# A change to a kernel

A Trainium2 kernel in Tile. Each change is traced through the code before it is run; then its result is given, and at the end why.

## The inputs

From the reference program:

~~~python
kernel_name = 'mk_gnn_resnorm_d1_gnn_r16_466f2a'
~~~

The reference program's inputs, by name, type and shape:

~~~text
x: float32 [3125, 128]
src: int32 [100000]
dst: int32 [100000]
edge_type_5: int32 [100000]
L0_gnn_W_Q: float32 [5, 8, 128, 16]
L0_gnn_W_K: float32 [5, 8, 128, 16]
L0_gnn_W_V: float32 [5, 8, 128, 16]
L0_gnn_attn_bias: float32 [5, 8]
L0_gnn_out_proj_w: float32 [128, 128]
L0_gnn_out_proj_b: float32 [128]
L0_gnn_ln_gamma: float32 [128]
L0_gnn_ln_beta: float32 [128]
~~~

## The kernel

This version passes the check below. Parts that the changes do not touch are left out, as marked.

~~~python
from contextlib import ExitStack
import concourse.bass as bass
import concourse.tile as tile
from concourse import mybir
from concourse._compat import with_exitstack
from concourse.masks import make_identity
F32 = mybir.dt.float32
BF16 = mybir.dt.bfloat16
I32 = mybir.dt.int32
AF = mybir.ActivationFunctionType
ALU = mybir.AluOpType
AX = mybir.AxisListType
PSUM = bass.MemoryType.PSUM
DRAM = bass.MemoryType.DRAM
P = 128
# ... lines 16 to 18 left out
R = 5
HEADS = 8
HD = 16
H = 128
E = 100000
# ... lines 24 to 29 left out
J = 34
# ... lines 31 to 34 left out
GE = 512
T = GE // P
NGR = -(-E // GE)
HG = 99
HR = NGR - HG
G3 = 3
STEPS = [NGR % G3] + [G3] * (NGR // G3)
NST = len(STEPS)
G0 = [sum(STEPS[:k]) for k in range(NST + 1)]
AT = [(k, i) for k in range(NST) for i in range(STEPS[k])]
WN = 25
WR = WN * R
RH = 3
QN = 8
QR = QN * R
NTILE = -(-E // P)
LANES = R * HEADS
L3 = G3 * LANES
SEG = 64
WIDE = GE + 2 * SEG
MW = WIDE + 1
PADS = GE - SEG - (E - (NGR - 1) * GE) + (2 * HG - NGR) * (GE - SEG)
PW = H + HEADS
FAR = 4000
KVB = 4
# ... lines 60 to 67 stand in the diff
SHUT = -(2.0 ** 126)
@with_exitstack
def gnn_kernel(
    ctx: ExitStack,
    tc: tile.TileContext,
    x: bass.AP,
    src: bass.AP,
    dst: bass.AP,
    edge_type: bass.AP,
    w_q: bass.AP,
    w_k: bass.AP,
    w_v: bass.AP,
    attn_bias: bass.AP,
    out_w: bass.AP,
    out_b: bass.AP,
    gamma: bass.AP,
    beta: bass.AP,
    out: bass.AP,
):
# ... lines 87 to 89 left out
    with tc.manual_schedule():
        windowed_path(
            tc, n_bad_i, x, src, dst, edge_type, w_q, w_k, w_v, attn_bias, out_w, out_b,
# ... lines 93 to 95 left out
    with tc.If(n_bad > 0):
        general_path(
            tc, x, src, dst, edge_type, w_q, w_k, w_v, attn_bias, out_w, out_b, gamma, beta, out
        )
assert G0[-1] == NGR
def slack(b):
    n = min(P * b, N)
    e = E * n / N
    return int(5.0 * max(e * (1 - e / E), 0.0) ** 0.5) + 16 if 0 < n < N else 0
def full_at(b):
    last = P * E // N * (b + 1) + slack(b + 1)
    return -(-min(E, last) // GE) - 1 if b < NT - 1 else NGR - 1
def tiles_of(g):
    return -(-min(GE, E - g * GE) // P)
def block_of(g):
    return min(
        b for b in range(NT)
        if b == NT - 1 or P * E // N * (b + 1) - slack(b + 1) >= min(E, (g + 1) * GE)
    )
def windowed_path(
    tc, n_bad_i, x, src, dst, edge_type, w_q, w_k, w_v, attn_bias, out_w, out_b, gamma, beta, out
):
    nc = tc.nc
    ctx = ExitStack()
    const = ctx.enter_context(tc.tile_pool(name="const", bufs=1))
# ... lines 121 to 123 left out
    key_d = dram.tile([NGR, GE], BF16, name="key_d")
    msk_d = dram.tile([NGR, MW], BF16, name="msk_d")
    def keep(name, shape, dt=F32):
        return const.tile(shape, dt, name=name)
    idx = keep("idx", [P, T, NGR], I32)
    nkey = keep("nkey", [P, T, NGR])
    over = keep("over", [P, NGR, R])
    shut = keep("shut", [P, R, NT0], BF16)
    first = keep("first", [1, NGR], I32)
    first15 = keep("first15", [1, NGR * T], I32)
# ... lines 134 to 140 left out
    wq = keep("wq", [P, R, H])
    wkv = keep("wkv", [P, R, 2, H])
    xg = keep("xg", [P, EARLY, H])
    xi = keep("xi", [P, EARLY], I32)
    nkx = keep("nkx", [P, EARLY])
    def kv_tile(name, n):
        pool = ctx.enter_context(tc.tile_pool(name=f"pool_{name}", bufs=1))
        return pool.tile([P, n * T * G3, KVW], F32, name=name)
    early = kv_tile("kv_early", KVA)
    ahead = ctx.enter_context(tc.tile_pool(name="ahead", bufs=1))
    pre = ExitStack()
    load = pre.enter_context(tc.tile_pool(name="load", bufs=1))
    pps = pre.enter_context(tc.tile_pool(name="pps", bufs=1, space=PSUM))
    work = pre.enter_context(tc.tile_pool(name="work", bufs=2))
# ... lines 155 to 162 stand in the diff
    xn = keep("xn", [P, NT, H])
    nc.vector.memset(xn[:, NT - 1, :], 0.0)
    fr = load.tile([1, NGR * T], I32, name="fr")
    nc.vector.memset(fr[:, NTILE:], 0)
# ... lines 167 to 178 stand in the diff
        )
    def load_weights(queue, t, a):
        rows = a.rearrange("r k h d -> (r k) (h d)")
        for p0, p1 in ((0, 32), (32, R * HEADS)):
            queue.dma_start(t[p0:p1, :], rows[p0:p1])
    load_weights(nc.scalar, wn[: R * HEADS, :], w_k)
    load_weights(nc.sync, wn[R * HEADS :, :], w_v)
    load_x(0, 2)
    load_x(2, 4, nc.scalar)
    def load_rows(name, a, pad):
        t = load.tile([HG, 2, GE], I32, name=name)
        nc.vector.memset(t[:, 1, :], pad)
        nc.sync.dma_start(t[:, 0, :], a[: HG * GE].rearrange("(g i) -> g i", i=GE))
        nc.sync.dma_start(
# ... lines 193 to 199 stand in the diff
    mid = SEG + 1
    dst_w = load.tile([HG, 2, mid + GE + SEG], I32, name="dst_w")
    nc.vector.memset(dst_w[:, 1, :], FAR)
    nc.vector.memset(dst_w[:, 0, :mid], -1)
    def rows_of(first, n):
        return bass.AP(
            tensor=dst.tensor, offset=dst.offset + first * GE - mid, ap=[[GE, n], [1, mid + GE + SEG]]
# ... lines 207 to 217 stand in the diff
    dst_r = dst_w[:, :, mid : mid + GE]
    load_x(4, 8)
# ... lines 220 to 239 stand in the diff
        nc.gpsimd.iota(
            t, pattern=pattern, base=base, channel_multiplier=mult,
            allow_small_or_imprecise_dtypes=True,
        )
        return t
    row_of = iota("row_of", [[0, 1]], 1, mult=1)
    wide_at = iota("wide_at", [[1, R * P]], R * P)
    row_at = wide_at[:, :P]
    five = iota("five", [[R, WN]], WN, mult=-1, pool=load)
    relf = iota("relf", [[1, R]], R, pool=load)
    nrel = iota("nrel", [[-1, R]], R, pool=load)
    lane = iota("lane", [[LANES, G3], [HEADS, R], [1, HEADS]], L3, mult=-1, pool=load)
    eps_t = keep("eps_t", [P, 1])
# ... lines 253 to 258 left out
    lo = load.tile([1, NGR], F32, name="lo")
    hi = load.tile([1, NGR], F32, name="hi")
    def lowest(i):
        if i == 0:
            nc.vector.memset(lo, 0.0)
        for b in range(i, NT - 1, 4):
            a, e = (full_at(b + j) + 1 if b + j < NT - 1 else NGR for j in range(2))
            if a < e:
                nc.vector.memset(lo[:, a:e], float(P * (b + 1)))
    def highest(i):
        for b in range(i, NT, 4):
            mine = [g for g in range(NGR) if block_of(g) == b]
            if mine:
                nc.vector.memset(hi[:, mine[0] : mine[-1] + 1], float(P * (b + 1) - 1))
# ... lines 273 to 293 stand in the diff
        xT = work.tile([P, P], F32, name="xT", bufs=6)
        (nc.vector.tensor_copy if b == 0 else nc.scalar.copy)(xT, tp)
        return xT
    xT = {b: turn(b) for b in range(2)}
    kv_to = wkv.rearrange("h r s (k d) -> h s r k d", d=HD)
    q_to = wq.rearrange("h r (k d) -> h r k d", d=HD)
    for n, d0 in enumerate(range(0, HD, 4)):
        wp = pps.tile([P, 4, 2, R, HEADS], F32, name="wp", tag="pr", bufs=4)
        for d in range(4):
            nc.tensor.transpose(
                wp[:, d].rearrange("h s r k -> h (s r k)"), wn[:, d0 + d :: HD],
                ident[: 2 * R * HEADS, : 2 * R * HEADS],
            )
        for s in range(2):
            (nc.scalar.copy if n % 2 else nc.vector.tensor_copy)(
                kv_to[:, s, :, :, d0 : d0 + 4], wp[:, :, s].rearrange("h d r k -> h r k d")
            )
    held = {}
# ... lines 312 to 314 left out
    def query_weights(d0):
        wnq = held["wnq"]
        wp = pps.tile([P, 8, R, HEADS], F32, name="wpq", tag="wp", bufs=2)
        for d in range(8):
            nc.tensor.transpose(
                wp[:, d].rearrange("h r k -> h (r k)"), wnq[:, d0 + d :: HD],
                ident[: R * HEADS, : R * HEADS],
            )
        nc.scalar.copy(q_to[:, :, :, d0 : d0 + 8], wp.rearrange("h d r k -> h r k d"))
    frf = load.tile([1, NGR], F32, name="frf")
    gap = load.tile([P, NGR], F32, name="gap")
    def begins():
        nc.vector.tensor_copy(frf, fr[:, ::T])
        nc.vector.tensor_copy(first, fr[:, ::T])
        nc.vector.tensor_scalar_mul(first15, fr, float(R * 3))
        fp = pps.tile([P, NGR], F32, name="fp", tag="tr", bufs=2)
        nc.tensor.matmul(fp, ones[0:1, :], frf, start=True, stop=True)
        firsts = load.tile([P, NGR], F32, name="firsts")
        nc.vector.tensor_copy(firsts, fp)
        nc.vector.memset(gap[:, 0:1], 0.0)
        nc.vector.tensor_tensor(
            gap[:, 1:], firsts[:, 1:], firsts[:, : NGR - 1], op=ALU.subtract
        )
    def spills():
        nc.vector.scalar_tensor_tensor(
            gap[:, 1:], gap[:, 1:], float(R), nkey[:, T - 1, : NGR - 1],
            op0=ALU.mult, op1=ALU.add,
        )
        nc.vector.tensor_tensor(
            over,
            gap[:, :, None].to_broadcast([P, NGR, R]),
            nrel[:, None, :].to_broadcast([P, NGR, R]),
            op=ALU.is_equal,
# ... lines 348 to 353 left out
    def weights_b():
        for i in range(G3):
# ... lines 356 to 361 left out
    def project_weights():
        nc.vector.tensor_scalar(floor, floor, -4.0, NEG4, op0=ALU.mult, op1=ALU.add)
        nc.vector.tensor_tensor(lift, lift, beta_t[0:1, :], op=ALU.subtract)
        op_ = pps.tile([P, P], F32, name="op_", tag="tr", bufs=2)
        nc.tensor.transpose(op_, ow, ident)
        nc.scalar.copy(out_wT, op_)
    row_in = keep("row_in", [P, 1])
    gather_heads = keep("gather_heads", [P, G3, HEADS])
    def lanes():
        third = load.tile([P, 2], I32, name="third")
        nc.vector.tensor_scalar_mul(third[:, 0:1], row_of, 171.0)
        nc.vector.tensor_scalar(
            third[:, 1:2], third[:, 0:1], 9, None, op0=ALU.arith_shift_right
        )
        nc.vector.tensor_copy(row_in, third[:, 1:2])
        nc.vector.tensor_scalar(rsum, five, 0.0, None, op0=ALU.is_le)
        nc.vector.scalar_tensor_tensor(
            rsum, five, -float(R), rsum, op0=ALU.is_gt, op1=ALU.mult
        )
        nc.vector.tensor_scalar(lane, lane, 0.0, None, op0=ALU.is_equal)
        nc.vector.tensor_reduce(
            gather_heads, lane.rearrange("p (i r k) -> p i k r", r=R, k=HEADS), AX.X, ALU.add
# ... lines 384 to 390 stand in the diff
            pr = pps.tile([P, 4, H], F32, name="pr", tag="pr", bufs=4)
            nc.tensor.matmul(
                pr[:, : c1 - c0, :], xT, wf[:, c0:c1, :], start=True, stop=True
            )
            if n != 1:
                nc.scalar.copy(kvs[:, c0:c1, :], pr[:, : c1 - c0, :])
            else:
                nc.vector.tensor_copy(kvs[:, c0:c1, :], pr[:, : c1 - c0, :])
            done = (c0, c1) if b == NT - 1 else (0, c1)
            if b == NT - 1 or c1 == 2 * R:
                nc.sync.dma_start(
                    rows[:, done[0] * H : done[1] * H],
                    kvs[:n_, done[0] : done[1]].rearrange("p s h -> p (s h)"),
                )
    kvrow = load.tile([HG, 2, GE], F32, name="kvrow")
    keyr = load.tile([HG, 2, GE], F32, name="keyr")
    near = load.tile([HG, 2, T], F32, name="near")
    typr = load.tile([HG, 2, GE], F32, name="typr")
    def keys_a():
# ... lines 410 to 412 left out
        for s in range(2):
            nc.vector.tensor_scalar(
                keyr[:, s, :], dst_r[:, s, :], basef[:, s : s + 1], float(R),
                op0=ALU.subtract, op1=ALU.mult,
# ... lines 417 to 422 left out
    def keys_b():
        nc.vector.tensor_tensor(keyr, keyr, typ_r, op=ALU.add)
        keyb = load.tile([HG, 2, GE], BF16, name="keyb")
        nc.vector.tensor_tensor(
# ... lines 427 to 429 left out
            op=ALU.subtract,
        )
        to_rows(key_d, keyb)
    def keys_c():
        nc.vector.scalar_tensor_tensor(
            kvrow.rearrange("g s i -> g (s i)"), src_r.rearrange("g s i -> g (s i)"), float(R),
            typ_r.rearrange("g s i -> g (s i)"), op0=ALU.mult, op1=ALU.add,
# ... lines 437 to 447 left out
    def along(a, s, put):
        ep = pps.tile([P, T, HG], F32, name="ep", tag="wp", bufs=2)
        for t in range(T):
            nc.tensor.transpose(ep[:, t, :], a[:, s, t * P : (t + 1) * P], ident[:HG, :HG])
# ... lines 452 to 457 left out
    def turn_types(s):
        ep = pps.tile([P, HG, T], F32, name="et", tag="wp", bufs=2)
        for t in range(T):
            nc.tensor.transpose(ep[:, :, t], typr[:, s, t * P : (t + 1) * P], ident[:HG, :HG])
        return ep
    def put_typ(ep, s, r):
        n = HR if s else HG
        nc.vector.tensor_scalar(
            shut[:, r, s * HG * T : (s * HG + n) * T],
            ep[:, :n].rearrange("p g t -> p (g t)"), float(r), SHUT,
            op0=ALU.not_equal, op1=ALU.mult,
        )
    srt = load.tile([HG, 2, GE], BF16, name="srt")
    def sorted_rows():
        nc.vector.tensor_tensor(
            srt[:, :, : GE - 1], dst_r[:, :, : GE - 1], dst_r[:, :, 1:], op=ALU.is_gt
        )
    def count_rows():
        nc.vector.tensor_reduce(vio[:HG, 0:1], srt[:, :, : GE - 1], AX.XY, ALU.add)
    def short_rows():
        nc.vector.tensor_tensor(
            srt[:, :, : GE - SEG], dst_r[:, :, : GE - SEG], dst_r[:, :, SEG:], op=ALU.is_equal
        )
    def count_short():
        nc.vector.tensor_reduce(vio[:HG, 1:2], srt[:, :, : GE - SEG], AX.XY, ALU.add)
    lrf = load.tile([1, 2, NGR], F32, name="lrf")
    def wide_ends():
        nc.vector.tensor_copy(lrf[:, 0, :], lr)
        nc.vector.tensor_tensor(lrf[:, 1, :], lrf[:, 0, :], frf, op=ALU.subtract)
        nc.vector.tensor_scalar(
            lrf[:, 1, :], lrf[:, 1, :], float(WN - 1), None, op0=ALU.is_gt, op1=ALU.add,
# ... lines 489 to 494 left out
    def sorted_ends():
        counted(3, lrf[:, 0, : NGR - 1], frf[:, 1:], ALU.is_gt)
# ... lines 497 to 500 left out
    def short_tiles():
        spans = load.tile([HG, 2, T], F32, name="spans")
        nc.vector.tensor_tensor(
            spans, dst_r[:, :, P - 1 :: P], dst_r[:, :, ::P], op=ALU.subtract
        )
        nc.vector.tensor_scalar(
            spans, spans, float(QN - 1), None, op0=ALU.is_gt, op1=ALU.add,
# ... lines 508 to 510 left out
        nc.vector.tensor_tensor(
            last, lr[:, NGR - 1 :], fr[:, NTILE - 1 : NTILE], op=ALU.subtract
        )
        nc.vector.tensor_scalar(
            vio[0:1, 7:8], last, float(QN - 1), None, op0=ALU.is_gt
        )
    def checks():
        vp = pps.tile([P, 8], F32, name="vp", tag="tr", bufs=2)
        nc.tensor.matmul(vp, ones, vio, start=True, stop=True)
        nc.vector.tensor_reduce(vio[:, 0:1], vp, AX.X, ALU.add)
        nc.vector.tensor_scalar_add(n_bad_i, vio[0:1, 0:1], -float(PADS + 1))
    typ_ep = {}
    def types(s, rs):
        def run():
            if s not in typ_ep:
                typ_ep[s] = turn_types(s)
            for r in rs:
                put_typ(typ_ep[s], s, r)
        return run
    def late_x():
# ... lines 531 to 537 stand in the diff
        4: [late_x, lambda: highest(0), lambda: highest(1)],
        5: [lanes],
        6: [weights_b, lambda: highest(2), lambda: highest(3)],
        7: [keys_a],
        8: [keys_c],
        9: [lambda: along(kvrow, 0, put_idx)],
        10: [lambda: along(kvrow, 1, put_idx), begins],
        11: [keys_b],
        12: [sorted_rows, short_tiles],
        13: [masks_a],
        14: [masks_b, wide_ends],
        15: [count_rows, sorted_ends],
        16: [short_rows, early_ends],
        17: [count_short, late_ends],
# ... lines 552 to 558 stand in the diff
            q_d[b * P * R * 3 : (b + 1) * P * R * 3, :].rearrange("(p c) h -> p (c h)", c=3 * R),
            q3.rearrange("p r s h -> p (r s h)"),
        )
    first_q = 4
    live = {}
    def groups(k):
        return range(G0[k], G0[k + 1]) if 0 <= k < NST else ()
    def starts(table, a, b, engine):
        _, at = nc.values_load_multi_w_load_instructions(
            table[0:1, a:b],
            engines=[engine],
            min_val=0,
            max_val=(N - 1) * (R * 3 if table is first15 else 1),
            skip_runtime_bounds_check_because="destinations are nodes",
        )
        return at
# ... lines 575 to 583 stand in the diff
            b = min(a + T, B0[k + 1])
            for j, f in enumerate(starts(first15, a, b, SPE)):
                nc.sync.dma_start(qw[:, a + j - B0[k], :], q_d[bass.ds(f, 3 * QR), :])
    made = {}
    def turned_q(b):
        tp = pps.tile([P, P], F32, name="tp", tag="tr", bufs=2)
# ... lines 590 to 596 stand in the diff
        nc.tensor.matmul(pr[:, :n_], made["xt", b], wq[:, c0:c1, :], start=True, stop=True)
        made["pr", b, c0] = pr[:, :n_]
        nc.scalar.copy(made["q3", b][:, c0:c1, 0, :], pr[:, :n_])
    def parts_q(b, c0, c1):
        pr, q3 = made["pr", b, c0], made["q3", b][:, c0:c1]
        nc.vector.tensor_tensor(pr, pr, q3[:, :, 0, :], op=ALU.subtract)
        nc.scalar.copy(q3[:, :, 1, :], pr)
        nc.vector.tensor_tensor(q3[:, :, 2, :], pr, q3[:, :, 1, :], op=ALU.subtract)
    for b in range(NT):
        if b + 2 < NT:
            xT[b + 2] = turn(b + 2)
        table(b, xT.pop(b))
        for f in side.get(b, ()):
            f()
# ... lines 611 to 615 left out
    for n, (b, c0, c1) in enumerate(halves):
# ... lines 617 to 619 left out
        for h in halves[max(n - 1, 0) : n] + (halves[-1:] if n == len(halves) - 1 else []):
            parts_q(*h)
            if h[1]:
                store_rows(h[0], made["q3", h[0]])
# ... lines 624 to 631 left out
    late = kv_tile("kv_late", KVB - KVA)
    mid = ps.tile([P, 4 * P], F32, name="mid")
    flow = ctx.enter_context(tc.tile_pool(name="flow", bufs=2))
    def place(k):
        at = k % KVB
        return (early, at * T * G3) if at < KVA else (late, (at - KVA) * T * G3)
    def runs(a, b):
        out_ = []
        for q in range(a, b):
            k = AT[q // T][0]
            kv, at = place(k)
            at += q - T * G0[k]
            if out_ and out_[-1][0] is kv and out_[-1][2] == at:
                out_[-1][2] += 1
# ... lines 646 to 652 stand in the diff
                continue
            ((kv, at, _),) = runs(q, q + 1)
            nc.gpsimd.indirect_dma_start(
                out=kv[:, at, :], out_offset=None, in_=kv_d[:, :],
                in_offset=bass.IndirectOffsetOnAxis(
                    ap=idx[:, q % T, q // T : q // T + 1], axis=0
                ),
            )
    def turn_q(b):
        tp = mid[:, 3 * P :]
        nc.tensor.transpose(tp, xn[:, b, :], ident)
        live["tp", b] = tp
    def turned(b):
        live["xT", b] = xT = flow.tile([P, P], F32, name="xTq", bufs=1)
        nc.scalar.copy(xT, live.pop(("tp", b)))
    def queries(b, c0, c1):
        if c0 == 0:
            live["q3", b] = flow.tile([P, R, 3, H], BF16, name="q3", bufs=2)
        pr = ps.tile([P, c1 - c0, H], F32, name="prq", tag="fin")
        nc.tensor.matmul(pr, live["xT", b], wq[:, c0:c1, :], start=True, stop=True)
        live["pr", b, c0] = pr, live["q3", b][:, c0:c1], c1 - c0
    def first_part(b, c0):
        pr, q3, n = live["pr", b, c0]
        nc.scalar.copy(q3[:, :, 0, :], pr)
    def remainder(b, c0):
        pr, q3, n = live.pop(("pr", b, c0))
        nc.vector.tensor_tensor(pr, pr, q3[:, :, 0, :], op=ALU.subtract)
        live["rem", b, c0] = pr, q3
    def second_part(b, c0):
        rem, q3 = live["rem", b, c0]
        nc.scalar.copy(q3[:, :, 1, :], rem)
    def third_part(b, c0):
        rem, q3 = live.pop(("rem", b, c0))
        nc.vector.tensor_tensor(q3[:, :, 2, :], rem, q3[:, :, 1, :], op=ALU.subtract)
    def store_q(b):
        live.pop(("xT", b))
        store_rows(b, live.pop(("q3", b)))
    def fetch_masks(k):
        n = len(groups(k))
        live["mk", k] = mk = flow.tile([L3, MW], BF16, name="mk", bufs=3)
        rows = msk_d[G0[k] : G0[k] + n]
        nc.sync.dma_start(
# ... lines 695 to 707 stand in the diff
        live["qe", k] = qe = ps.tile([P, T * G3, H], F32, name="qe")
        dest = [qe[:, j, :] for j in range(min(n, T * G3))]
        if k == 0:
            live["qe0"] = qe0 = ps.tile([P, H], F32, name="qe0", tag="fin")
            dest = [qe0] + dest
        for j in range(n):
            nc.tensor.matmul(
                dest[j], hot[:, j * P : (j + 1) * P], qw[:, j, :], start=True, stop=True
            )
    def heads(a):
        return a.rearrange("p g (k d) -> p g k d", d=HD)
    def products(k):
        a, b = B0[k], B0[k + 1]
        qe = live.pop(("qe", k))
        if k == 0:
            ((kv, c0, c1),) = runs(0, 1)
            nc.vector.tensor_tensor(
                kv[:, c0, :H], kv[:, c0, :H], live.pop("qe0"), op=ALU.mult
# ... lines 726 to 728 left out
        for kv, c0, c1 in runs(a, b):
            m = n + c1 - c0
            nc.vector.tensor_tensor(
                kv[:, c0:c1, :H], kv[:, c0:c1, :H], qe[:, n:m], op=ALU.mult
            )
            n = m
    def lanes_of(k):
        if ("lx", k) not in live:
            live["lx", k] = flow.tile([P, T * (G3 + 1), R, HEADS], F32, name="lx", bufs=2)
# ... lines 738 to 750 left out
    def logits(k):
        n = len(groups(k))
        lx = lanes_of(k)
        live["lt", k] = ps.tile([P, T * GE // 2], F32, name="lt")
        into = lx.rearrange("p (u j) r k -> p j u r k", u=T)
        a, m = max(B0[k], 1), B0[k + 1] - max(B0[k], 1)
        if k == 0:
            l0 = flow.tile([P, T * G3, HEADS], F32, name="lg", bufs=1)[:, :1]
# ... lines 759 to 761 left out
            nc.vector.memset(lx[P - SEG :, (T - 2) * (G3 + 1)], 0.0)
        lg = flow.tile([P, T * G3, HEADS], F32, name="lg", bufs=1)[:, :m]
        n = 0
        for kv, c0, c1 in runs(a, B0[k + 1]):
# ... lines 766 to 770 left out
    def closed_lanes(k):
        n, lg, lx = len(groups(k)), live.pop(("lg", k)), live["lx", k]
        into = lx.rearrange("p (u j) r k -> p j u r k", u=T)
        a, m = max(B0[k], 1), lg.shape[1]
        if m == T * n:
            closed(into[:, 1 : n + 1], lg, a)
        else:
            closed(into[:, 1:n], lg[:, : T * (n - 1)], a)
            closed(into[:, n : n + 1, : T - 1], lg[:, T * (n - 1) :], a + T * (n - 1))
            nc.vector.memset(lx[:SEG, (T - 1) * (G3 + 1) + n], 0.0)
    def pass_on(k):
        n = len(groups(k))
        if k + 1 < NST:
# ... lines 784 to 790 left out
    def turned_lanes(k, c, p, w, t, j):
        n = len(groups(k))
        j += (t + T - 1) % T * (G3 + 1)
        nc.tensor.transpose(
            live["lt", k][: n * LANES, c : c + w],
            live["lx", k][p : p + w, j : j + n].rearrange("p g r k -> p (g r k)"),
            ident[p : p + w, p : p + w],
        )
    def turn_logits(k):
# ... lines 800 to 802 left out
        turned_lanes(k, 2 * SEG + GE, 0, SEG, 0, 1)
    def keep_logits(k):
        n = len(groups(k)) * LANES
        ls = flow.tile([L3, GE], F32, name="ls", bufs=2)
        nc.scalar.copy(ls[:n], live["lt", k][:n, 2 * SEG : 2 * SEG + GE])
        live["ls", k] = ls
    def early_places(k):
        e = early_at[k]
        live["diag"] = at = flow.tile([P, R * P], F32, name="diag", bufs=1)
        nc.scalar.activation(at, wide_at, AF.Abs, bias=nkx[:, e : e + 1], scale=1.0)
        nc.scalar.activation(at, at, AF.Relu, bias=1.0, scale=-1.0)
    def early_turn(k, lt):
        e, at = early_at[k], live.pop("diag")
        for c0, c1 in ((0, GE), (GE, R * P)):
            nc.tensor.matmul(lt[:, c0:c1], xg[:, e, :], at[:, c0:c1], start=True, stop=True)
        live["xr"] = flow.tile([P, R * P], F32, name="xr", bufs=1)
    def early_turned(lt):
        nc.scalar.copy(live["xr"], lt[:, : R * P])
    def early_rows(k):
        xr = live.pop("xr")
# ... lines 823 to 828 left out
    def early_keep(k):
        ((kv, c0, _),) = runs(B0[k + 1] - 1, B0[k + 1])
        nc.scalar.copy(kv[:, c0, :], live.pop("rows"))
    def scans(k):
        n = len(groups(k)) * LANES
        mk, lt = live.pop(("mk", k)), live["lt", k][:n, SEG : SEG + WIDE]
# ... lines 835 to 840 left out
    def less_max(k):
        n = len(groups(k)) * LANES
        lt, ls = live.pop(("lt", k)), live["ls", k]
        nc.vector.scalar_tensor_tensor(
            ls[:n], lt[:n, 2 * SEG : 2 * SEG + GE], floor[:n], ls[:n],
            op0=ALU.max, op1=ALU.subtract,
# ... lines 847 to 851 left out
    def turn_exps(k):
        n = len(groups(k))
        ls = live.pop(("ls", k))
# ... lines 855 to 862 left out
    def weights(k):
        n = T * len(groups(k))
        live["wv", k] = wv = flow.tile([P, T * G3, PW], F32, name="wv")
        nc.scalar.copy(wv[:, :n, H:], live["ex", k])
    def weigh(k, g0=0, g1=None):
        a, b = T * g0, T * (len(groups(k)) if g1 is None else g1)
        wv, ex = live["wv", k], live["ex", k]
        kv, at = place(k)
        nc.vector.tensor_tensor(
            heads(wv[:, a:b, :H]), heads(kv[:, at + a : at + b, H:]),
            ex[:, a:b, :, None].to_broadcast([P, b - a, HEADS, HD]), op=ALU.mult,
        )
    def places(g):
        k, i = AT[g]
        if k == NST - 1:
            at = end_slot()[:, i * T * WR :][:, : T * WR].rearrange("p (t w) -> p t w", t=T)
        else:
            at = flow.tile([P, T, WR], F32, name="at", bufs=5)
        n = tiles_of(g)
        for t in range(n):
            nc.scalar.activation(
                at[:, t, :], row_at[:, :WR], AF.Abs, bias=nkey[:, t, g : g + 1], scale=1.0
            )
        nc.scalar.activation(at[:, :n], at[:, :n], AF.Relu, bias=1.0, scale=-1.0)
        live["at", g] = at
    def sums(g):
        k, i = AT[g]
        pp = total(k)[:, i]
        at, wv = live.pop(("at", g)), live["wv", k]
        end = tiles_of(g) - 1
        for t in range(end + 1):
# ... lines 894 to 900 left out
            nc.tensor.matmul(
                pp[:WR], at[:, t, :], wv[:, T * i + t, :], start=(t == 0), stop=(t == end)
            )
        if i == 0:
            live.pop(("wv", k - 1), None)
    def both(k):
        if ("both", k) not in live:
            live["both", k] = ps.tile([P, G3 * (PW + HEADS + WN)], F32, name="both")
        return live["both", k]
    def total(k):
        return both(k)[:, : G3 * PW].rearrange("p (g c) -> p g c", g=G3)
    def norm(k):
        n, pp = len(groups(k)), total(k)
        tot = live["both", k][:, G3 * PW : G3 * (PW + HEADS)].rearrange("p (g c) -> p g c", g=G3)[:WR, :n]
# ... lines 915 to 921 stand in the diff
            den[:, :, :, None].to_broadcast([WR, n, HEADS, HD]),
            op=ALU.mult,
        )
        live["o5", k] = o5
        live.pop(("both", k))
    def relations(k, room=None):
        o5 = live.pop(("o5", k))
        if room is None:
            room = both(k + 1)[:, G3 * (PW + HEADS) :]
        live["nodes", k] = nodes = room[:, : G3 * WN].rearrange("p (g w) -> p g w", g=G3)
        for i, g in enumerate(groups(k)):
            nc.tensor.matmul(nodes[:, i], o5[:, i], rsum[:WR], start=True, stop=True)
    def by_node(k):
        for i, f in enumerate(starts(first, G0[k], G0[k + 1], ACTE)):
            nc.scalar.copy(oT[:, bass.ds(f, WN)], live["nodes", k][:, i])
    def end_slot():
        kv, at = place(NST - 4)
        return kv.rearrange("p n c -> p (n c)")[:, at * KVW : (at + T * G3) * KVW]
# ... lines 940 to 955 left out
    def pair():
        return flow.tile([P, 2, nc.vector.BN_AGGR_DIM], F32, name="mv", bufs=4)
    def moments(mv, h, n):
        stats = flow.tile([P, nc.vector.BN_STATS_DIM], F32, name="stats")
# ... lines 960 to 968 left out
    def residual(b):
# ... lines 970 to 973 left out
        h = flow.tile([P, H], F32, name="h", bufs=2)
        nc.vector.tensor_tensor(h[:n], live.pop(("pj", b))[:n], xb[:n], op=ALU.add)
        moments(live["mv", b][:, 0, :], h[:n], n)
        live["h", b] = h
    def roots(b, c0=0, c1=2):
        sd = flow.tile([P, 2], F32, name="sd")
# ... lines 980 to 983 left out
    def norms(b):
        sd, c0, c1 = live.pop(("sd", b))
        mv = live["mv", b]
        nc.vector.reciprocal(sd[:, c0:c1], sd[:, c0:c1])
        if b < NT and c0 == 0:
            n = min(P, N - b * P)
            h = live.pop(("h", b))
            nc.vector.scalar_tensor_tensor(
                h[:n], h[:n], mv[:n, 0, 0:1], gamma_t[:n], op0=ALU.subtract, op1=ALU.mult
            )
            y = flow.tile([P, H], F32, name="y")
            nc.vector.scalar_tensor_tensor(
                y[:n], h[:n], sd[:n, 0:1], xn[:n, b, :], op0=ALU.mult, op1=ALU.add
# ... lines 997 to 1003 left out
        if b and c1 == 2:
            n = min(P, N - (b - 1) * P)
            z = flow.tile([P, H], F32, name="z")
            nc.vector.tensor_scalar(
                z[:n], live.pop(("y", b - 1))[:n], mv[:n, 1, 0:1], sd[:n, 1:2],
                op0=ALU.subtract, op1=ALU.mult,
            )
            live["z", b - 1] = z
    def store_z(b):
        n = min(P, N - b * P)
        z = live.pop(("z", b))
# ... lines 1015 to 1020 left out
        done_at[b] = max(done_at[b], done_at[b - 1] + 1)
    begun = max(b for b in range(NT) if done_at[b] < NST)
    block_at = {k: b for b, k in done_at.items() if b < begun}
    q_from = {}
    for b in range(first_q, NT):
        q = T * min(g for g in range(NGR) if min(block_of(g) + 1, NT - 1) >= b)
        q_from[b] = max(k for k in range(NST) if B0[k] <= q) - 6
    for b in range(NT - 2, first_q - 1, -1):
        q_from[b] = min(q_from[b], q_from[b + 1] - 2)
    assert q_from[first_q] >= 0
    q_at = {k: b for b, k in q_from.items()}
    for k in range(AHEAD):
        gather(k)
    fetch_rows(0)
# ... lines 1035 to 1041 stand in the diff
    fetch_rows(2)
    def take(k):
        if k + 3 < NST:
            fetch_keys(k + 3)
            fetch_rows(k + 3)
        if k + 2 < NST:
            fetch_masks(k + 2)
    def half(k):
        if k - 1 in q_at:
            return q_at[k - 1], 0, RH
        return (q_at[k - 2], RH, R) if k - 2 in q_at else (None, 0, 0)
    for k in range(NST):
        new, old = k >= 1, k >= 2
        q0, (q, c0, c1), (q1, d0, _) = q_at.get(k), half(k), half(k - 1)
        done, rooted = block_at.get(k), block_at.get(k - 1)
        place_g, sum_g = list(groups(k - 1)), list(groups(k - 1))
        def place_next():
            if place_g:
                places(place_g.pop(0))
        def sum_next():
            if sum_g:
                sums(sum_g.pop(0))
        soon, near = k + 2 in early_at, k + 1 in early_at
# ... lines 1065 to 1071 left out
        if k == NST - 2:
            places(G0[k + 1])
        elif k == NST - 1:
            place_next()
            place_g.append(G0[k] + 1)
        products(k)
        if k + 1 < NST:
# ... lines 1079 to 1095 left out
        if k + AHEAD < NST:
# ... lines 1097 to 1101 left out
        if k == NST - 1:
# ... lines 1103 to 1117 left out
        if k < NST - 1:
            place_next()
        if k == NST - 1:
            places(G0[k] + 2)
        if k + 2 < NST:
            spot(k + 2)
# ... lines 1124 to 1126 left out
        if k == NST - 1:
# ... lines 1128 to 1145 left out
        if k < NST - 1:
# ... lines 1147 to 1150 left out
    k = NST - 1
    rest = [begun, begun + 1, begun + 2]
    g = list(groups(k))
    assert rest[-1] == NT - 1 and done_at[begun - 1] < k - 1 and done_at[begun] < k
    assert full_at(rest[1]) < G0[k] and len(g) == G3
    room = ps.tile([P, T * G3, H], F32, name="qe").rearrange("p n h -> p (n h)")
    fin = ps.tile([P, RH * H], F32, name="prq", tag="fin")
    live["both", k] = room[:, : G3 * (PW + HEADS + WN)]
    weights(k)
    roots(begun)
    for i in range(G3):
# ... lines 1162 to 1164 left out
    relations(k - 1, room[:, GE:])
# ... lines 1166 to 1172 left out
    relations(k, room[:, 2 * GE :])
# ... lines 1174 to 1188 left out
def general_path(
    ctx: ExitStack,
    tc: tile.TileContext,
    x: bass.AP,
    src: bass.AP,
    dst: bass.AP,
    edge_type: bass.AP,
    w_q: bass.AP,
    w_k: bass.AP,
    w_v: bass.AP,
    attn_bias: bass.AP,
    out_w: bass.AP,
    out_b: bass.AP,
    gamma: bass.AP,
    beta: bass.AP,
    out: bass.AP,
):
    nc = tc.nc
    const = ctx.enter_context(tc.tile_pool(name="const", bufs=1))
# ... lines 1208 to 1221 left out
    load = load_ctx.enter_context(tc.tile_pool(name="load", bufs=1))
    def load_edges(name, a, pad):
# ... lines 1224 to 1228 left out
        rest = E - 127 * C
        nc.sync.dma_start(t[127:128, :rest], a[127 * C : E].rearrange("(p c) -> p c", p=1))
        return t
    dst_t = load_edges("dst_t", dst, 0)
# ... lines 1233 to 1239 left out
    ident = const.tile([P, P], F32, name="ident")
    make_identity(nc, ident)
# ... lines 1242 to 1255 left out
    before = const.tile([P, P], F32, name="before")
    nc.vector.tensor_scalar(before, step_i, 0.0, None, op0=ALU.is_gt)
# ... lines 1258 to 1266 left out
    nc.vector.scalar_tensor_tensor(
        pay[:, :, 0], typ_t, float(NP), src_t, op0=ALU.mult, op1=ALU.add
    )
    nc.vector.scalar_tensor_tensor(
        pay[:, :, 1], typ_t, float(NP), dst_t, op0=ALU.mult, op1=ALU.add
    )
    def scatter(table, group):
        for j in range(C):
# ... lines 1275 to 1280 left out
            tc.declare_no_dep(st.ins, group=group, reason="every edge has a row of its own")
            tc.add_to_no_dep_group(group, st.ins)
# ... lines 1283 to 1288 left out
    def rank_by_digit(n_values):
# ... lines 1290 to 1292 left out
        with tc.For_i(0, n_values, 1):
            nc.vector.tensor_scalar(here, digit, value, None, op0=ALU.is_equal)
            nc.vector.tensor_tensor_scan(run, ones_c, here, 0.0, op0=ALU.mult, op1=ALU.add)
# ... lines 1296 to 1299 left out
            nc.vector.scalar_tensor_tensor(run, run, off, here, op0=ALU.add, op1=ALU.mult)
# ... lines 1301 to 1320 left out
    def transposed(in_, name):
        t = ps.tile([P, P], F32, name=name, tag="tr", bufs=2)
        nc.tensor.transpose(t, in_, ident)
        return t
    out_wT = const.tile([P, H], F32, name="out_wT")
    with tc.tile_pool(name="proj", bufs=2) as proj:
# ... lines 1327 to 1341 left out
        for i in range(NT):
# ... lines 1343 to 1345 left out
            kvs = proj.tile([P, R, 2, H], F32, name="kvs")
            kvf = kvs.rearrange("p r s h -> p (r s) h")
            for n, (b0, b1) in enumerate(((0, 4), (4, 7), (7, 11), (11, 15))):
                pr = ps.tile([P, 4, H], F32, name="pr", bufs=3)
# ... lines 1350 to 1361 left out
            nc.sync.dma_start(kv_rows[i * P : (i + 1) * P], kvs.rearrange("p r s h -> p r (s h)"))
    last_i = const.tile([P, P], I32, name="last_i")
    with tc.tile_pool(name="hist", bufs=2) as hist:
# ... lines 1365 to 1370 left out
        for g in range(NG):
            hot = hist.tile([P, 2, J, P], BF16, name="hot")
            for s in range(2):
                nc.vector.tensor_tensor(
                    hot[:, s],
                    lane[:, None, :].to_broadcast([P, J, P]),
                    digits[:, s, g * J : (g + 1) * J, None].to_broadcast([P, J, P]),
                    op=ALU.is_equal,
                )
            for j in range(J):
                nc.tensor.matmul(
                    table,
                    hot[:, 0, j, :],
                    hot[:, 1, j, :],
# ... lines 1385 to 1395 left out
        nc.vector.tensor_tensor_scan(
            first[:, 1:], ones, ends[:, 1, :], first0, op0=ALU.mult, op1=ALU.add
# ... lines 1398 to 1400 left out
        nc.vector.scalar_tensor_tensor(last, n_edges, 0.0, last, op0=ALU.is_gt, op1=ALU.mult)
        nc.vector.tensor_scalar_add(last_i, last, float(EP))
# ... lines 1403 to 1410 left out
    with tc.tile_pool(name="flow", bufs=2) as flow:
        old = None
        for g in range(NG):
            j0 = g * J
            q = flow.tile([P, J, QW], F32, name="q")
            kv = flow.tile([P, J, KVW], F32, name="kv")
# ... lines 1417 to 1426 left out
            st = flow.tile([P, J, SW], F32, name="st")
# ... lines 1428 to 1430 left out
            nc.vector.tensor_tensor(q[:, :, :H], q[:, :, :H], kv[:, :, :H], op=ALU.mult)
            lg = flow.tile([P, J, HEADS], F32, name="lg")
# ... lines 1433 to 1446 left out
            ex = flow.tile([P, 2, J, HEADS], F32, name="ex")
            nc.vector.tensor_tensor(ex[:, 1], lg, m, op=ALU.subtract)
            if old is None:
                nc.vector.memset(ex[:, 0, 0, :], 0.0)
            else:
                nc.vector.tensor_tensor(
                    ex[:, 0, 0, :], old[:, J - 1, H + HEADS :], m[:, 0, :], op=ALU.subtract
                )
            nc.vector.tensor_tensor(ex[:, 0, 1:, :], m[:, :-1, :], m[:, 1:, :], op=ALU.subtract)
# ... lines 1456 to 1464 left out
            nc.vector.tensor_tensor(
# ... lines 1466 to 1468 left out
                op=ALU.mult,
            )
            nc.vector.tensor_copy(s, ex[:, 1])
            for c in range(H + HEADS):
                k = c // HD if c < H else c - H
                nc.vector.tensor_tensor_scan(
# ... lines 1475 to 1478 left out
                    op0=ALU.mult,
# ... lines 1480 to 1484 left out
    with tc.tile_pool(name="carry", bufs=1) as carry:
# ... lines 1486 to 1489 left out
        same = carry.tile([P, P], F32, name="same")
        nc.vector.scalar_tensor_tensor(
# ... lines 1492 to 1495 left out
            op0=ALU.is_equal,
            op1=ALU.mult,
        )
        shut = carry.tile([P, P], F32, name="shut")
        nc.vector.tensor_scalar(
            shut, transposed(same, "same_t"), 1.0, BIG, op0=ALU.subtract, op1=ALU.mult
# ... lines 1502 to 1510 left out
        for k in range(HEADS):
            row = transposed(cm[:, k : k + 1].to_broadcast([P, P]), "cm_row")
            nc.vector.tensor_scalar(
                part[:, k, :], row, tm[:, k : k + 1], 0.0, op0=ALU.subtract, op1=ALU.max
            )
        nc.scalar.activation(part, part, AF.Exp, scale=-0.25)
        nc.vector.tensor_tensor(
            part, part, same[:, None, :].to_broadcast([P, HEADS, P]), op=ALU.mult
# ... lines 1519 to 1526 left out
        nc.vector.tensor_scalar(lead, idx[:, :, 1], key0, None, op0=ALU.is_equal)
# ... lines 1528 to 1542 left out
        nc.vector.tensor_tensor(f[:, 0, :], got[:, H + HEADS :], nm, op=ALU.subtract)
        nc.vector.tensor_tensor(f[:, 1, :], cm, nm, op=ALU.subtract)
        nc.scalar.activation(f, f, AF.Exp, scale=0.25)
        add = carry.tile([P, H + HEADS], F32, name="add")
        for t, a, n in ((new, got, 0), (add, came, 1)):
            nc.vector.tensor_tensor(
# ... lines 1549 to 1551 left out
                op=ALU.mult,
            )
            nc.vector.tensor_tensor(
                t[:, H : H + HEADS], a[:, H : H + HEADS], f[:, n, :], op=ALU.mult
# ... lines 1556 to 1563 left out
    with tc.tile_pool(name="node", bufs=3) as node:
        def normed(y, h):
# ... lines 1566 to 1572 left out
            nc.vector.tensor_scalar(y, h, mv[:, 0:1], sd, op0=ALU.subtract, op1=ALU.mult)
        for i in range(NT):
# ... lines 1575 to 1586 left out
            o5 = node.tile([P, R, HEADS, HD], F32, name="o5")
            for r in range(R):
                nc.vector.tensor_tensor(
                    o5[:, r],
                    sg[:, r, :H].rearrange("p (k d) -> p k d", k=HEADS),
                    den[:, r, :, None].to_broadcast([P, HEADS, HD]),
                    op=ALU.mult,
                )
            o = node.tile([P, H], F32, name="o")
            nc.vector.tensor_reduce(o, o5.rearrange("p r k d -> p (k d) r"), AX.X, ALU.add)
# ... lines 1597 to 1605 left out
            nc.vector.tensor_tensor(y, y, gamma_t, op=ALU.mult)
# ... lines 1607 to 1612 left out
_INS = [
    "x",
    "src",
    "dst",
# ... lines 1617 to 1643 left out
~~~

## The check

Each version is built for the chip and then run in the instruction-level simulator with its race detector on. The run must end, and the outputs must be finite and agree with the reference within bounds. A version can fail by a data race, a semaphore race, a deadlock, NaN or inf, wrong values, a read of memory that it has not written, or a refusal by the build. The simulator fills memory that was never written with NaN and refuses most reads of bytes that still belong to an earlier tile. Tile gives a tile its slot at its first write; tiles of one tag take their slots in the order in which the code first writes them, while other ready work may be reordered; a deadlock over slots is found when the kernel is built. The race detector takes semaphore waits and drains, with what follows from them, as order. Queue order serves between TensorE's matmuls and transposes, except in the row-tile case below; on another engine it does not order a compute instruction's write after an earlier compute instruction's read, whatever the distance. It also counts as data races, when nothing orders them, two engines on one PSUM bank and 32-partition quadrant, reads included; two matmuls from different row tiles of one tiling mode into one bank and quadrant; and two Pool instructions in which different Q7 cores both read or both write the same 16 partitions, the cores being counted from each operand's start partition. A wait on an engine's compute instruction covers its earlier compute instructions. Most reads of SBUF or PSUM bytes last written under another tensor's name are refused, padding included.

## Change 1, to the kernel above

~~~diff
--- before.py
+++ after.py
@@ -60,8 +60,8 @@
 KVA = 2
 AHEAD = 3
 EARLY0 = 2
-EARLY3 = 21
-EARLY = 2 * EARLY3
+ROUND, OFROUND, ROUNDS = 7, 6, 9
+EARLY = OFROUND * ROUNDS
 NT0 = NGR * T
 B0 = [0] + [T * g + 1 for g in G0[1:-1]] + [NT0]
 TB = T * G3 + 1
@@ -155,8 +155,10 @@
     zero = load.tile([P, GE], BF16, name="zero")
     nc.vector.memset(zero, 0.0)
     none = pps.tile([P, GE], F32, name="none", tag="pr", bufs=4)
-    for _ in range(18):
-        nc.tensor.matmul(none, zero[:, :P], zero, start=True, stop=True)
+    def busy(n):
+        for _ in range(n):
+            nc.tensor.matmul(none, zero[:, :P], zero, start=True, stop=True)
+    busy(14)
     ident = keep("ident", [P, P])
     make_identity(nc, ident)
     full = (NT - 1) * P
@@ -167,12 +169,14 @@
     wn = load.tile([2 * R * HEADS, H * HD], F32, name="wn", tag="wn")
     se = load.tile([EARLY, 2, P], I32, name="se")
     for i, a in enumerate((src, edge_type)):
-        for j in range(2):
-            at = a.offset + T * G0[EARLY0 + j + 1] * P
-            nc.gpsimd.dma_start(
-                se[j * EARLY3 : (j + 1) * EARLY3, i, :],
-                bass.AP(tensor=a.tensor, offset=at, ap=[[3 * T * G3 * P, EARLY3], [1, P]]),
-            )
+        at = a.offset + T * G0[EARLY0 + 1] * P
+        step = T * G3 * P
+        nc.gpsimd.dma_start(
+            se[:, i, :],
+            bass.AP(
+                tensor=a.tensor, offset=at, ap=[[ROUND * step, ROUNDS], [step, OFROUND], [1, P]]
+            ),
+        )
     def load_x(c0, c1, queue=nc.sync):
         queue.dma_start(
             xn[:, c0:c1, :], x[c0 * P : c1 * P].rearrange("(i p) h -> p i h", p=P)
@@ -193,7 +197,7 @@
             t[: HR - 1, 1, :], a[HG * GE : (NGR - 1) * GE].rearrange("(g i) -> g i", i=GE)
         )
         rest = E - (NGR - 1) * GE
-        nc.gpsimd.dma_start(
+        nc.scalar.dma_start(
             t[HR - 1 : HR, 1, :rest], a[(NGR - 1) * GE :].rearrange("(g i) -> g i", g=1)
         )
         return t
@@ -207,11 +211,11 @@
         )
     nc.sync.dma_start(dst_w[1:HG, 0, :], rows_of(1, HG - 1))
     nc.sync.dma_start(dst_w[: HR - 1, 1, :], rows_of(HG, HR - 1))
-    nc.gpsimd.dma_start(
+    nc.scalar.dma_start(
         dst_w[0:1, 0, mid:], dst[: GE + SEG].rearrange("(g i) -> g i", g=1)
     )
     rest = E - (NGR - 1) * GE
-    nc.gpsimd.dma_start(
+    nc.scalar.dma_start(
         dst_w[HR - 1 : HR, 1, : mid + rest],
         dst[(NGR - 1) * GE - mid :].rearrange("(g i) -> g i", g=1),
     )
@@ -220,20 +224,21 @@
     src_r = load_rows("src_r", src, 0)
     typ_r = load_rows("typ_r", edge_type, 0)
     lr = load.tile([1, NGR], I32, name="lr")
-    with nc.allow_non_contiguous_dma(reason="one element of each group"):
-        nc.gpsimd.dma_start(
-            fr[:, : NTILE - 1],
-            dst[: (NTILE - 1) * P].rearrange("(o g i) -> o g i", o=1, i=P)[:, :, 0],
-        )
-        nc.gpsimd.dma_start(
-            fr[:, NTILE - 1 : NTILE],
-            dst[(NTILE - 1) * P : (NTILE - 1) * P + 1].rearrange("(o g) -> o g", o=1),
-        )
-        nc.gpsimd.dma_start(
-            lr[:, : NGR - 1],
-            dst[: (NGR - 1) * GE].rearrange("(o g i) -> o g i", o=1, i=GE)[:, :, GE - 1],
-        )
-        nc.gpsimd.dma_start(lr[:, NGR - 1 :], dst[E - 1 : E].rearrange("(o g) -> o g", o=1))
+    def load_singles():
+        with nc.allow_non_contiguous_dma(reason="one element of each group"):
+            nc.gpsimd.dma_start(
+                fr[:, : NTILE - 1],
+                dst[: (NTILE - 1) * P].rearrange("(o g i) -> o g i", o=1, i=P)[:, :, 0],
+            )
+            nc.gpsimd.dma_start(
+                fr[:, NTILE - 1 : NTILE],
+                dst[(NTILE - 1) * P : (NTILE - 1) * P + 1].rearrange("(o g) -> o g", o=1),
+            )
+            nc.gpsimd.dma_start(
+                lr[:, : NGR - 1],
+                dst[: (NGR - 1) * GE].rearrange("(o g i) -> o g i", o=1, i=GE)[:, :, GE - 1],
+            )
+            nc.gpsimd.dma_start(lr[:, NGR - 1 :], dst[E - 1 : E].rearrange("(o g) -> o g", o=1))
     base = load.tile([HG, 2], I32, name="base")
     def iota(name, pattern, n, base=0, mult=0, dt=F32, pool=const):
         t = pool.tile([P, n], dt, name=name)
@@ -273,21 +278,27 @@
     def clear(i):
         n = -(-(N + WN) // 4)
         nc.vector.memset(oT[:, i * n : min((i + 1) * n, N + WN)], 0.0)
-    def early_nodes():
-        sef = load.tile([EARLY, 2, P], F32, name="sef")
-        nc.vector.tensor_copy(sef, se)
-        es = pps.tile([P, 2, EARLY], F32, name="es", tag="wp", bufs=2)
-        for i in range(2):
-            nc.tensor.transpose(es[:, i, :], sef[:, i, :], ident[:EARLY, :EARLY])
-        nc.vector.tensor_copy(xi, es[:, 0, :])
-        for e in [i + j * EARLY3 for i in range(EARLY3) for j in range(2)]:
+    sef = load.tile([EARLY, 2, P], F32, name="sef")
+    def early_turned_up(i):
+        es = pps.tile([P, EARLY], F32, name="es", tag="wp", bufs=2)
+        nc.vector.tensor_copy(sef[:, i, :], se[:, i, :])
+        nc.tensor.transpose(es, sef[:, i, :], ident[:EARLY, :EARLY])
+        return es
+    def early_types():
+        nc.vector.tensor_scalar(
+            nkx, early_turned_up(1), -float(P), row_of, op0=ALU.mult, op1=ALU.subtract
+        )
+    def early_nodes(e0, e1):
+        for e in range(e0, e1):
             nc.gpsimd.indirect_dma_start(
                 out=xg[:, e, :], out_offset=None, in_=x[:, :],
                 in_offset=bass.IndirectOffsetOnAxis(ap=xi[:, e : e + 1], axis=0),
             )
-        nc.vector.tensor_scalar(
-            nkx, es[:, 1, :], -float(P), row_of, op0=ALU.mult, op1=ALU.subtract
-        )
+    nc.vector.tensor_copy(xi, early_turned_up(0))
+    busy(4)
+    early_nodes(0, 4)
+    load_singles()
+    early_nodes(4, EARLY)
     def turn(b):
         tp = pps.tile([P, P], F32, name="tp", tag="tr", bufs=2)
         nc.tensor.transpose(tp, xn[:, b, :], ident)
@@ -384,7 +395,7 @@
         )
     def table(b, xT):
         n_ = P if b < NT - 1 else 64
-        kvs = work.tile([P, R * 2, H], F32, name="kvs", tag="kvs", bufs=3)
+        kvs = work.tile([P, R * 2, H], F32, name="kvs", tag="kvs", bufs=4)
         wf = wkv.rearrange("h r s c -> h (r s) c")
         rows = kv_d[b * P * R : (b * P + n_) * R, :].rearrange("(p r) c -> p (r c)", r=R)
         for n, (c0, c1) in enumerate(((0, 4), (4, 8), (8, 10))):
@@ -531,7 +542,7 @@
         load_x(20, NT - 1)
         nc.sync.dma_start(xn[: N - full, NT - 1, :], x[full:])
     side = {
-        0: [lambda: load_x(8, 11), early_nodes, lambda: clear(0)],
+        0: [lambda: load_x(8, 11), early_types, lambda: clear(0)],
         1: [lambda: load_x(11, 14), lambda: clear(1), lambda: lowest(0), lambda: lowest(1)],
         2: [lambda: load_x(14, 17), lambda: clear(2), lambda: lowest(2), lambda: lowest(3)],
         3: [lambda: load_x(17, 20), weights_a, lambda: clear(3)],
@@ -552,7 +563,7 @@
         18: [types(0, (0, 1)), load_query_weights],
         19: [types(0, (2, 3)), types(0, (4,))],
         20: [lambda: fetch_keys(0)],
-        21: [lambda: fetch_keys(1)],
+        22: [lambda: spot(0), lambda: fetch_keys(1)],
     }
     def store_rows(b, q3):
         nc.sync.dma_start(
@@ -575,9 +586,16 @@
     SPE, ACTE = mybir.EngineType.SP, mybir.EngineType.Activation
     def fetch_keys(k):
         n = B0[k + 1] - B0[k]
-        live["kt", k] = kt = ahead.tile([3 * QR, TB * P], BF16, name="kt", bufs=2)
+        live["kt", k] = kt = ahead.tile([3 * QR, TB * P], BF16, name="kt", bufs=1)
         keys = key_d.rearrange("g e -> (g e)")[B0[k] * P : B0[k + 1] * P]
         nc.sync.dma_start(kt[:, : n * P], keys.partition_broadcast(3 * QR))
+    def spot(k):
+        n = (B0[k + 1] - B0[k]) * P
+        hot = ahead.tile([3 * QR, TB * P], BF16, name="hot", bufs=1)
+        nc.vector.tensor_scalar(
+            hot[:, :n], live.pop(("kt", k))[:, :n], row_in[: 3 * QR], None, op0=ALU.is_equal
+        )
+        live["hot", k] = hot
     def fetch_rows(k):
         live["qw", k] = qw = ahead.tile([3 * QR, TB, H], BF16, name="qw", bufs=3)
         for a in range(B0[k], B0[k + 1], T):
@@ -590,7 +608,7 @@
         nc.tensor.transpose(tp, xn[:, b, :], ident)
         made["xt", b] = xt = work.tile([P, P], F32, name="xT", bufs=6)
         nc.scalar.copy(xt, tp)
-        made["q3", b] = work.tile([P, R, 3, H], BF16, name="q3", tag="kvs", bufs=3)
+        made["q3", b] = work.tile([P, R, 3, H], BF16, name="q3", tag="kvs", bufs=4)
     def product_q(b, c0, c1):
         n_ = c1 - c0
         pr = pps.tile([P, 4, H], F32, name="pr", tag="pr", bufs=4)
@@ -646,7 +664,10 @@
             else:
                 out_.append([kv, at, at + 1])
         return out_
-    early_at = {EARLY0 + 3 * i + j: i + j * EARLY3 for i in range(EARLY3) for j in range(2)}
+    early_at = {
+        EARLY0 + ROUND * i + j: OFROUND * i + j for i in range(ROUNDS) for j in range(OFROUND)
+    }
+    assert max(early_at) < NST - 1
     def gather(k):
         for q in range(T * G0[k], min(T * G0[k + 1], NTILE)):
             if q == T * G0[k] and k - 1 in early_at:
@@ -695,13 +716,6 @@
             mk[: n * LANES, :],
             bass.AP(tensor=rows.tensor, offset=rows.offset, ap=[[MW, n], [0, LANES], [1, MW]]),
         )
-    def spot(k):
-        n = (B0[k + 1] - B0[k]) * P
-        hot = ahead.tile([3 * QR, TB * P], BF16, name="hot", bufs=2)
-        nc.vector.tensor_scalar(
-            hot[:, :n], live.pop(("kt", k))[:, :n], row_in[: 3 * QR], None, op0=ALU.is_equal
-        )
-        live["hot", k] = hot
     def spread_q(k):
         hot, qw = live.pop(("hot", k)), live.pop(("qw", k))
         n = B0[k + 1] - B0[k]
@@ -915,7 +929,7 @@
         nc.vector.tensor_scalar_add(tot, pp[:WR, :n, H:PW], 1e-12)
         den = flow.tile([WR, G3, HEADS], F32, name="den", bufs=1)[:, :n]
         nc.vector.reciprocal(den, tot)
-        o5 = flow.tile([WR, G3, H], F32, name="o5")
+        o5 = flow.tile([WR, G3, H], F32, name="o5", bufs=1)
         nc.vector.tensor_tensor(
             o5[:, :n].rearrange("p g (k d) -> p g k d", d=HD),
             pp[:WR, :n, :H].rearrange("p g (k d) -> p g k d", d=HD),
@@ -1035,7 +1049,6 @@
     fetch_rows(1)
     fetch_masks(0)
     fetch_masks(1)
-    spot(0)
     spread_q(0)
     spot(1)
     fetch_keys(2)
~~~

### Trace

1. The diff, in order.
- Constants: `EARLY` goes from 42 to `OFROUND * ROUNDS` = 54. This sizes `xg`, `xi`, `nkx`, `se` and `sef`.
- `busy(n)`: 18 warm-up matmuls into `none` become 14 here and 4 later (tag "pr").
- `se` loads: two DMAs per array become one, with a three-level source.
- `load_rows` and two `dst_w` edge pieces: the issuing queue moves from gpsimd to scalar.
- `load_singles`: the `fr` and `lr` loads are wrapped in a function and called later.
- `early_nodes` is split: `es` becomes two one-plane PSUM tiles of tag "wp", and the indirect gathers move before the table loop.
- `kvs`/`q3`: bufs 3 to 4, both sites.
- `side`: `early_types` at 0; key 21 becomes 22 with `spot(0)` before `fetch_keys(1)`.
- `kt` and `hot`: bufs 2 to 1; `spot` is defined earlier.
- `early_at` has a new formula and an assert. `o5` bufs becomes 1. The `spot(0)` before `spread_q(0)` is removed.

2. Early indices. `NGR` = 196, so `STEPS` = [1] + 65 threes, `NST` = 66 and `G0[k]` = 3k-2 for k >= 1. The early row of step k stands for tile `B0[k+1]-1` = 4·`G0[k+1]`. The load starts at tile 4·`G0[3]` = 28, steps 12 tiles within a round and 84 between rounds. First trip: k=2, e=0, tile 28 = 4·G0[3]. Middle: i=4, j=3, k=33, e=27, tile 28+336+36 = 400 = 4·G0[34] = 4·100. Last: k=2+56+5 = 63, e=53, tile 28+672+60 = 760 = 4·G0[64] = 4·190. The assert needs 63 < 65, which holds. Tile 760 lies below 782, so the source stays inside `src`.

3. Is a [9, 6, 128] source legal against the [54, 128] destination? Both name 6912 elements in the same order. Destination partitions come from dim 0 alone, as the Trainium skill requires of an SBUF operand; only the DRAM side has more levels. `fetch_masks` already pairs `ap=[[MW, n], [0, LANES], [1, MW]]` with a two-level `mk[: n * LANES, :]`, so this split shape is accepted by the same builder.

4. `early_turned_up(0)`. The DMA on gpsimd writes `se[:, 0, :]`; VectorE casts it to `sef[:, 0, :]`; TensorE transposes [54,128] with `ident[:EARLY, :EARLY]` into `es` [128,54]; VectorE copies it to `xi`. Every byte has a writer in front of it: `make_identity(nc, ident)` is earlier, and `row_of`'s iota precedes both calls. `es` takes 216 bytes of one bank. `es` for types takes the other "wp" slot, and both have ended before `ep` or `wpq` needs a third turn. `nkx` = -128·type - row reads one PSUM tensor and a pointer scalar, which VectorE may do.

5. `busy(4)` writes `none` after that transpose. Does another "pr" tile need its slot first? The first printed one is `wp` in the `kv_to` loop, after `busy(4)`. So no wait goes backwards. Nothing reads `none`.

6. Gathers. `early_nodes(0, 4)` and `early_nodes(4, EARLY)` cover 54 columns once each, each with `xi` written. `load_singles()` sits between them and is still ahead of `begins` at side 10 and `wide_ends` at side 14. `memset(fr[:, NTILE:], 0)` writes columns apart from the two DMAs. The later load of `fr` has no earlier printed reader.

7. Scalar-queue loads. The pad memsets on VectorE and the DMAs over them touch the same bytes, so Tile makes the wait whichever queue issues. These are plain, uncast copies, which the Trainium skill allows on ACT's HWDGE.

8. `kt` with one slot, up to the loop. Order in code: fetch(0) at b=20, `spot(0)` then fetch(1) at b=22, `spread_q(0)`, `spot(1)`, `fetch_keys(2)`. Each fetch follows the last reader of the preceding `kt`. `row_in` comes from `lanes` at side 5; `key_d` from `keys_b` at side 11. Does b=22 occur? `NT` is in a left-out line; `load_x(17, 20)` then `load_x(20, NT - 1)` and the earlier key 21 fit 25 blocks but do not prove it.

9. `kt` inside the loop. `take(k)` writes `kt` of k+3; `spot(k + 2)` reads `kt` of k+2. With one slot, the write of `kt`(3) must come after `spot(2)`. If the code calls `take(k)` before `spot(k + 2)`, the slot still has a reader to come and the order could close a cycle. The call of `take` is in a left-out line. The prologue's order, `spot(1)` then `fetch_keys(2)` and `fetch_rows(2)`, is the pattern of a `take` behind `spot`. This stays open.

10. `hot` with one slot. `spot(0)`, `spread_q(0)` and `spot(1)` alternate in print. In step k the `spot(k + 2)` comes near the end; `spread_q(k+1)` is unprinted, with a branch `if k + 1 < NST:` standing ahead of it. TensorE reads of `hot`(k+1) then release the slot for VectorE.

11. `o5` with one slot. `norm(k)` writes it, `relations(k)` reads it. In the tail `relations(k - 1, room[:, GE:])` is printed ahead of `relations(k, room[:, 2 * GE :])`, with lines between where `norm(k)` fits. The loop's calls are left out.

12. Denser early steps: runs of six instead of two. `live["diag"]`, `live["xr"]` and `live["rows"]` have a single name each. Old early steps 2, 3, 5, 6 already had neighbours at distances one and two, so `soon` and `near` together occurred before. New is a distance-one pair on both sides at once; each stage pops its name before the next use if the order within a step is as it was. `gather` skips exactly `k - 1 in early_at`, so each skipped row is an early one.

13. Space. `xg` +6144, `xi` and `nkx` +96, `kt` and `hot` -6656: together -416 bytes. The main phase also loses 1536 for `o5`. The pre phase gains 5120 for the fourth `kvs`, a net +4704. Its total has left-out tiles and cannot be formed. `q3` takes 3840 of the 5120-byte slot. PSUM stays at tags tr 2, pr 4, wp 2, eight banks.

14. Weighing. No printed line shows a fault. The riskiest new access is the `kt` write of `take`. The printed `spot(0)` placed before `fetch_keys(1)` closes its prologue part; the loop part hangs on an unseen line, with a slot deadlock as the likeliest failure and the pre-phase space behind it. The forecast is a pass with moderate confidence.

Verdict before the run: it passes the check (chance of passing: 66 in 100).

### Result

The version passed the check.

## Why change 1 passed

A near version deadlocked:

~~~text
DeadlockException: Deadlock detected!
Tile kt_889 (needed by I-890, InstDMACopy from kernel.py::591) is waiting for a slot of tag 'kt' (without tag= or offset=, a tile's tag is its name) of pool 'ahead' (bufs=1); all of that tag's slots are held by kt_872.
Tile q3_939 (needed by I-976, InstTensorCopy from kernel.py::610) is waiting for a slot of tag 'kvs' of pool 'work' (bufs=4); all of that tag's slots are held by kvs_895, kvs_906, kvs_917, q3_934.
Tile pr_999 (needed by I-1000, InstMatmult from kernel.py::608) is waiting for a slot of tag 'pr' (without tag= or offset=, a tile's tag is its name) of pool 'pps' (bufs=4); all of that tag's slots are held by pr_963, pr_974, pr_981, pr_992.
[cut]
~~~

From that version to this one:

~~~diff
--- before.py
+++ after.py
@@ -564,5 +564,5 @@
         19: [types(0, (2, 3)), types(0, (4,))],
         20: [lambda: fetch_keys(0)],
-        21: [lambda: fetch_keys(1)],
+        22: [lambda: spot(0), lambda: fetch_keys(1)],
     }
     def store_rows(b, q3):
@@ -590,4 +590,11 @@
         keys = key_d.rearrange("g e -> (g e)")[B0[k] * P : B0[k + 1] * P]
         nc.sync.dma_start(kt[:, : n * P], keys.partition_broadcast(3 * QR))
+    def spot(k):
+        n = (B0[k + 1] - B0[k]) * P
+        hot = ahead.tile([3 * QR, TB * P], BF16, name="hot", bufs=1)
+        nc.vector.tensor_scalar(
+            hot[:, :n], live.pop(("kt", k))[:, :n], row_in[: 3 * QR], None, op0=ALU.is_equal
+        )
+        live["hot", k] = hot
     def fetch_rows(k):
         live["qw", k] = qw = ahead.tile([3 * QR, TB, H], BF16, name="qw", bufs=3)
@@ -710,11 +717,4 @@
             bass.AP(tensor=rows.tensor, offset=rows.offset, ap=[[MW, n], [0, LANES], [1, MW]]),
         )
-    def spot(k):
-        n = (B0[k + 1] - B0[k]) * P
-        hot = ahead.tile([3 * QR, TB * P], BF16, name="hot", bufs=1)
-        nc.vector.tensor_scalar(
-            hot[:, :n], live.pop(("kt", k))[:, :n], row_in[: 3 * QR], None, op0=ALU.is_equal
-        )
-        live["hot", k] = hot
     def spread_q(k):
         hot, qw = live.pop(("hot", k)), live.pop(("qw", k))
@@ -1050,5 +1050,4 @@
     fetch_masks(0)
     fetch_masks(1)
-    spot(0)
     spread_q(0)
     spot(1)
~~~

The easiest break is the single `kt` slot: `name="kt", bufs=1`. `fetch_keys(1)` needs the slot that `fetch_keys(0)` filled, and only the reader `spot(0)` gives it back. The line that keeps this right is `22: [lambda: spot(0), lambda: fetch_keys(1)],`, with `spot` defined before the table loop so that the call resolves there.

The near version had `21: [lambda: fetch_keys(1)],` and called `spot(0)` only in the prologue, after the query loop over `halves`. Its message says `kt_889` waits for a slot of tag `kt` held by `kt_872`, likely the tiles of `fetch_keys(1)` and `fetch_keys(0)`.

The rest of the cycle is likely this. That fetch sits on `nc.sync`, ahead of the later table stores and `store_rows`. So the four `kvs` slots stay held, `q3_939` waits, `pr_999` waits behind it, and VectorE never gets past `parts_q` to `spot(0)`. The message names the slots and holders; the queue links come from the code.

The rule is the message's: a tile waits until a slot of its tag is released. Before the change `kt` had `bufs=2`, so the second fetch needed no release.

On a chip. No chip run of this version is shown, and a pass in the simulator leaves that open.

The trace in hindsight. The forecast was right. Step 8 decided it: it puts `spot(0)` ahead of `fetch_keys(1)` and sees that each fetch follows the last reader of the slot. It does not follow what a stuck fetch would hold up on `nc.sync`, the stores of `kvs` and `q3`, which the near version's message shows.

The counts of steps 2 and 13 recompute: 196 groups, tiles 28, 400 and 760, -416 and +4704 bytes.

Steps 9 to 12 rest in part on left-out loop lines; step 8 leaves `NT` open. The pass settles these: block 22 occurs, since `spot(1)` pops `("kt", 1)`; `take`, `hot` and `o5` meet no slot deadlock; the early stages hold; and the pre-phase space of step 13 fits.

To carry over. When a tag is cut to one slot under `manual_schedule`, list the first write of each tile of the tag with the last use, read or write, of the tile before it, and check that this use is emitted before the write. Include the stores that queue behind the waiting DMA on the same issuing engine.
